# A change to a kernel

A Trainium2 kernel in Tile for eight cores. Each change is traced through the code before it is run; then its result is given, and at the end why.

## The inputs

From the reference program:

~~~python
kernel_name = 'mk_seq_postln_d2_jaxref_r8_34c032'
~~~

The reference program's inputs, by name, type and shape, before any split over the cores:

~~~text
L0_attn_hidden_states: bfloat16 [2, 512, 512]
L0_attn_Wq: bfloat16 [4096, 512]
L0_attn_bq: bfloat16 [4096]
L0_attn_Wk: bfloat16 [1024, 512]
L0_attn_bk: bfloat16 [1024]
L0_attn_Wv: bfloat16 [1024, 512]
L0_attn_bv: bfloat16 [1024]
L0_attn_Wo: bfloat16 [512, 4096]
L0_attn_M: bfloat16 [8, 128, 128]
L0_attn_z: bfloat16 [8, 128]
L0_ffn_w_gate: bfloat16 [1376, 512]
L0_ffn_w_up: bfloat16 [1376, 512]
L0_ffn_w_down: bfloat16 [512, 1376]
L1_attn_Wqkv: bfloat16 [512, 384]
L1_attn_bqkv: bfloat16 [384]
L1_attn_Wo: bfloat16 [128, 512]
L1_attn_bo: bfloat16 [512]
L1_ffn_w_gate: bfloat16 [1376, 512]
L1_ffn_w_up: bfloat16 [1376, 512]
L1_ffn_w_down: bfloat16 [512, 1376]
~~~

## The kernel

This version passes the check below.

~~~python
import concourse.bass as bass
from concourse import mybir
from concourse.masks import make_identity
A = mybir.AluOpType
AF = mybir.ActivationFunctionType
BF = mybir.dt.bfloat16
F32 = mybir.dt.float32
ALL = ("core_a", "core_b", "hbm")
TRUNC = 0.5 - 2.0**-16
MAGIC = 1.5 * 2.0**23
def input_shard_spec():
    return {
        "L0_attn_Wq": (ALL, None),
        "L0_attn_bq": (ALL,),
        "L0_attn_Wo": (None, ALL),
        "L0_attn_M": (ALL, None, None),
        "L0_attn_z": (ALL, None),
        "L0_ffn_w_gate": (ALL, None),
        "L0_ffn_w_up": (ALL, None),
        "L0_ffn_w_down": (ALL, None),
        "L1_ffn_w_gate": (ALL, None),
        "L1_ffn_w_up": (ALL, None),
        "L1_ffn_w_down": (ALL, None),
    }
def kernel(tc, ins, outs):
    nc = tc.nc
    V, S, G, T, SP = nc.vector, nc.scalar, nc.gpsimd, nc.tensor, nc.sync
    out = outs[0]
    with tc.sbuf_pool(name="sb", bufs=1) as sb, tc.psum_pool(
        name="tp", bufs=2
    ) as tpp, tc.psum_pool(name="acc", bufs=6) as accp:
        def tile(shape, dt, name):
            return sb.tile(shape, dt, name=name)
        def section(*sends):
            sems = [(tc.alloc_semaphore(s[0] + "_r"), tc.alloc_semaphore(s[0] + "_l")) for s in sends]
            done = {}
            for (rs, ls), s in zip(sems, sends):
                done[rs, 16] = [s[1]]
                done[ls, 16] = [s[3]]
            with tc.tile_critical(done=done):
                for (rs, ls), (name, dst, dst_ap, src, src_ap, kw) in zip(sems, sends):
                    G.remote_dma_broadcast_einops(dst_ap, src_ap, remote_sem=rs, local_sem=ls, **kw)
        def acc(name):
            return accp.tile([128, 512], F32, name=name, tag="acc")
        def tp():
            return tpp.tile([128, 1024], BF, name="tpt", tag="tp")
        def vcopy(o, i):
            V.tensor_copy(o, i)
        def scopy(o, i):
            S.activation(o, i, AF.Copy)
        xall = tile([128, 8, 512], BF, "xall")
        wq = tile([128, 512], BF, "wq")
        wo = tile([128, 4, 512], BF, "wo")
        m_sb = tile([128, 128], BF, "m_sb")
        z_sb = tile([128, 1], BF, "z_sb")
        bq_sb = tile([128, 1], BF, "bq_sb")
        wn = {}
        for layer in (0, 1):
            for nm in ("gate", "up"):
                wn[layer, nm] = tile([86, 2, 512], BF, f"w{layer}{nm}")
            wn[layer, "down"] = tile([64, 1376], BF, f"w{layer}down")
        wqkv = tile([128, 4, 384], BF, "wqkv")
        wo1 = tile([128, 512], BF, "wo1")
        bqk = tile([128, 2], BF, "bqk")
        bv = tile([128, 128], BF, "bv")
        bo = tile([128, 512], BF, "bo")
        xr = ins["L0_attn_hidden_states"][:, :, :].flatten_outer_dims().rearrange("(r p) c -> p r c", p=128)
        SP.dma_start(out=xall[:, 0:2, :], in_=xr[:, 0:2, :])
        S.dma_start(out=wq[:], in_=ins["L0_attn_Wq"][0:128, :])
        SP.dma_start(out=xall[:, 2:4, :], in_=xr[:, 2:4, :])
        S.dma_start(out=xall[:, 4:6, :], in_=xr[:, 4:6, :])
        SP.dma_start(out=xall[:, 6:8, :], in_=xr[:, 6:8, :])
        S.dma_start(out=bq_sb[:], in_=ins["L0_attn_bq"][0:128].unsqueeze(1))
        S.dma_start(out=z_sb[:], in_=ins["L0_attn_z"][:, :].rearrange("o d -> d o"))
        SP.dma_start(out=m_sb[:], in_=ins["L0_attn_M"][0])
        SP.dma_start(out=wo[:], in_=ins["L0_attn_Wo"][:, :].rearrange("(t p) c -> p t c", p=128))
        def load_ffn(layer):
            for nm in ("gate", "up"):
                SP.dma_start(out=wn[layer, nm][:], in_=ins[f"L{layer}_ffn_w_{nm}"][:, :].rearrange("(a p) c -> p a c", p=86))
            SP.dma_start(out=wn[layer, "down"][:], in_=ins[f"L{layer}_ffn_w_down"][:, :])
        load_ffn(0)
        WO = tile([128, 8, 512], BF, "WO")
        WGU = {}
        WD = {}
        for layer in (0, 1):
            for nm in ("gate", "up"):
                WGU[layer, nm] = tile([128, 4 * 1376 + 32], BF, f"W{layer}{nm}")
            WD[layer] = [tile([128, 8, 6, 64], BF, f"W{layer}downA"), tile([128, 8, 5, 64], BF, f"W{layer}downB")]
        KV = tile([128, 8, 256], BF, "KV")
        RT = tile([128, 8, 128], BF, "RT")
        OUT = tile([128, 8, 512], BF, "OUT")
        wjunk = tile([128, 16], BF, "wjunk")
        WJ = tile([128, 8, 16], BF, "WJ")
        zeros = tile([128, 512], BF, "zeros")
        V.memset(zeros[:], 0.0)
        G.memset(wjunk[:], 0.0)
        ident = tile([128, 128], BF, "ident")
        make_identity(nc, ident[:])
        mhalf = tile([128, 1], F32, "mhalf")
        dum = tile([128, 1], F32, "dum")
        V.memset(mhalf[:], -0.5)
        V.memset(dum[:], 0.0)
        with tc.manual_schedule():
            def table(f):
                S.activation(dum[:], dum[:], f)
            def warm(n):
                p = acc("warm")
                for _ in range(n):
                    T.matmul(p[:], zeros[:, 0:128], zeros[:], start=True, stop=True)
            table(AF.Exp)
            for layer in (0, 1):
                for nm in ("gate", "up"):
                    G.memset(WGU[layer, nm][:, 4 * 1376 :], 0.0)
            section(("warm", WJ, WJ[:], wjunk, wjunk[:], dict(repeat="R p f -> S p R f")))
            warm(8)
            def transpose4(src, dst, evac):
                p = tp()
                for k in range(4):
                    T.transpose(p[:, k * 128 : (k + 1) * 128], src[:, k * 128 : (k + 1) * 128], ident[:])
                evac(dst, p[:, 0:512])
            def prep_gu(layer, nm, evac):
                src = wn[layer, nm]
                p = tp()
                for k in range(4):
                    for a in range(2):
                        T.transpose(p[:, k * 172 + a * 86 : k * 172 + (a + 1) * 86],
                                    src[:, a, k * 128 : (k + 1) * 128], ident[0:86, 0:86])
                st = tile([128, 688], BF, f"s{layer}{nm}")
                evac(st[:], p[:, 0:688])
                dst = WGU[layer, nm]
                return (f"g{layer}{nm}", dst, dst[:, 0 : 4 * 1376].rearrange("p (k r j) -> p k r j", k=4, r=8), st, st[:],
                        dict(repeat="R p (k j) -> S p k R j", sizes={"k": 4}))
            def prep_d(layer, evac):
                src = wn[layer, "down"]
                p = tp()
                for c in range(11):
                    n = 128 if c < 10 else 96
                    T.transpose(p[0:n, c * 64 : (c + 1) * 64], src[:, c * 128 : c * 128 + n], ident[0:64, 0:64])
                sa = tile([128, 384], BF, f"s{layer}da")
                sb_ = tile([128, 320], BF, f"s{layer}db")
                G.memset(sb_[64:128, 256:320], 0.0)
                evac(sa[:], p[:, 0:384])
                evac(sb_[:, 0:256], p[:, 384:640])
                evac(sb_[0:96, 256:320], p[0:96, 640:704])
                return [(f"d{layer}{i}", w, w[:].rearrange("p r c j -> p r (c j)"), s, s[:], dict(repeat="R p f -> S p R f"))
                        for i, (w, s) in enumerate(zip(WD[layer], (sa, sb_)))]
            wqT = tile([128, 512], BF, "wqT")
            xT = tile([128, 4, 1024], BF, "xT")
            bqf = tile([128, 1], F32, "bqf")
            sig = tile([128, 1024], BF, "sig")
            def x_transpose(j, evac):
                p = tp()
                for k in range(4):
                    for a in range(2):
                        T.transpose(p[:, k * 256 + a * 128 : k * 256 + (a + 1) * 128],
                                    xall[:, 2 * j + a, k * 128 : (k + 1) * 128], ident[:])
                evac(xT[:, :, j * 256 : (j + 1) * 256], p[:].rearrange("p (k t) -> p k t", k=4))
            def q_half(half):
                pq = acc("pq")
                for k in range(4):
                    T.matmul(pq[:], wqT[:, k * 128 : (k + 1) * 128], xT[:, k, half * 512 : (half + 1) * 512],
                             start=(k == 0), stop=(k == 3))
                e = tile([128, 512], F32, f"e{half}")
                r = tile([128, 512], F32, f"r{half}")
                S.activation(e[:], pq[:], AF.Exp, bias=bqf[:])
                V.tensor_scalar(r[:], pq[:], bqf[:], 0.0, A.add, A.max)
                V.scalar_tensor_tensor(sig[:, half * 512 : (half + 1) * 512], e[:], 1.0, r[:], A.min, A.add)
            def num_half(half):
                pden = acc("pden")
                pn = acc("pn")
                for c in range(4):
                    T.matmul(pden[:, c : c + 1], sig[:, half * 512 + c * 128 : half * 512 + (c + 1) * 128], z_sb[:],
                             start=True, stop=True)
                for c in range(4):
                    T.matmul(pn[:, c * 128 : (c + 1) * 128], sig[:, half * 512 + c * 128 : half * 512 + (c + 1) * 128],
                             m_sb[:], start=True, stop=True)
                den = tile([128, 4], F32, f"den{half}")
                V.tensor_scalar(den[:], pden[:, 0:4], 1e-6, None, A.add)
                V.reciprocal(den[:], den[:])
                ret = tile([128, 4, 128], BF, f"ret{half}")
                V.tensor_tensor(ret[:], pn[:].rearrange("p (h e) -> p h e", h=4),
                                den[:].unsqueeze(2).broadcast_to((128, 4, 128)), A.mult)
                return ret
            retT = tile([128, 1024], BF, "retT")
            x_transpose(0, vcopy)
            transpose4(wq, wqT[:], scopy)
            x_transpose(1, vcopy)
            vcopy(bqf[:], bq_sb[:])
            q_half(0)
            x_transpose(2, scopy)
            x_transpose(3, scopy)
            q_half(1)
            ret0 = num_half(0)
            ret1 = num_half(1)
            pwo = acc("pwo")
            for t in range(4):
                for g in range(4):
                    T.matmul(pwo[:, t * 128 : (t + 1) * 128], wo[:, t, g * 128 : (g + 1) * 128], ident[:],
                             start=(g == 0), stop=(g == 3))
            woT = tile([128, 512], BF, "woT")
            scopy(woT[:], pwo[:])
            transpose4(ret0[:].rearrange("p h e -> p (h e)"), retT[:, 0:512], scopy)
            transpose4(ret1[:].rearrange("p h e -> p (h e)"), retT[:, 512:1024], vcopy)
            sends = [
                ("wo", WO, WO[:], woT, woT[:], dict(repeat="R p f -> S p R f")),
                ("a2a", RT, RT[:], retT, retT[:].rearrange("p (s t) -> p s t", s=8), dict(rearrange="R p S t -> S p R t")),
                prep_gu(0, "gate", scopy),
                prep_gu(0, "up", vcopy),
                *prep_d(0, scopy),
            ]
            section(*sends)
            pid = T.snap(T.partition_id())
            po = acc("po")
            T.matmul(po[:], ident[:], xall[:, bass.ds(pid, 1), :], start=True, stop=False)
            for h in range(8):
                T.matmul(po[:], RT[:, h, :], WO[:, h, :], start=False, stop=(h == 7))
            def layer_norm(y, name):
                st = tile([128, 6], F32, name + "st")
                mv = tile([128, 2], F32, name + "mv")
                rs = tile([128, 1], F32, name + "rs")
                xb = tile([128, 512], BF, name + "xb")
                V.bn_stats(st[:], y[:])
                V.bn_aggr(mv[:], st[:])
                V.tensor_scalar(rs[:], mv[:, 1:2], 1e-5, None, A.add)
                G.tensor_tensor(rs[:], rs[:], mhalf[:], A.pow)
                V.tensor_scalar(xb[:], y[:], mv[:, 0:1], rs[:], A.subtract, A.mult)
                return xb, mv, rs
            def residual(y, mv, rs, name):
                xf = tile([128, 512], F32, name)
                V.tensor_scalar(xf[:], y[:], mv[:, 0:1], rs[:], A.subtract, A.mult)
                return xf
            x1b, mv1, rs1 = layer_norm(po, "l0")
            table(AF.Silu)
            for t in (wn[1, "gate"], wn[1, "up"], wn[1, "down"], wqkv, wo1, bqk, bv, bo):
                V.memset(t[0:1, 0:1] if len(t.shape) == 2 else t[0:1, 0, 0:1], 0.0)
            load_ffn(1)
            SP.dma_start(out=wqkv[:], in_=ins["L1_attn_Wqkv"][:, :].rearrange("(t p) c -> p t c", p=128))
            SP.dma_start(out=bqk[:], in_=ins["L1_attn_bqkv"][0:256].rearrange("(a d) -> d a", d=128))
            SP.dma_start(out=bv[:], in_=ins["L1_attn_bqkv"][256:384].partition_broadcast(128))
            SP.dma_start(out=wo1[:], in_=ins["L1_attn_Wo"][:, :])
            SP.dma_start(out=bo[:], in_=ins["L1_attn_bo"][:].partition_broadcast(128))
            GROUPS = ((0, 2), (2, 5), (5, 8), (8, 11))
            def ffn(layer, xb, mid=None):
                xT = tile([128, 512], BF, f"xT{layer}")
                transpose4(xb, xT[:], vcopy)
                if mid is not None:
                    mid()
                inter = tile([128, 11, 128], BF, f"inter{layer}")
                qs = []
                def finish(g):
                    q, s, n, io = qs[g]
                    V.scalar_tensor_tensor(q[:, 0:n], s[:, 0:n], -TRUNC, q[:, 0:n], A.mult, A.add)
                    V.tensor_scalar(q[:, 0:n], q[:, 0:n], MAGIC, MAGIC + 127.0, A.add, A.min)
                    V.tensor_scalar(io, q[:, 0:n], MAGIC - 128.0, MAGIC, A.max, A.subtract)
                for g, (c0, c1) in enumerate(GROUPS):
                    n = 128 * (c1 - c0)
                    ps = {}
                    for nm in ("gate", "up"):
                        w = WGU[layer, nm]
                        p = ps[nm] = acc("p" + nm)
                        for c in range(c0, c1):
                            for k in range(4):
                                T.matmul(p[:, (c - c0) * 128 : (c - c0 + 1) * 128],
                                         w[:, k * 1376 + c * 128 : k * 1376 + (c + 1) * 128],
                                         xT[:, k * 128 : (k + 1) * 128], start=(k == 0), stop=(k == 3))
                    sg = tile([128, 384], F32, f"sg{g}")
                    S.activation(sg[:, 0:n], ps["gate"][:, 0:n], AF.Silu, scale=1.0 / 128 if layer == 0 else 1.0)
                    io = inter[:, c0:c1, :].rearrange("p c t -> p (c t)")
                    if layer == 1:
                        V.tensor_tensor(io, ps["up"][:, 0:n], sg[:, 0:n], A.mult)
                    else:
                        q = tile([128, 384], F32, f"q{g}")
                        s = tile([128, 384], F32, f"sn{g}")
                        V.tensor_tensor(q[:, 0:n], ps["up"][:, 0:n], sg[:, 0:n], A.mult)
                        S.activation(s[:, 0:n], q[:, 0:n], AF.Sign)
                        qs.append((q, s, n, io))
                        if g:
                            finish(g - 1)
                if layer == 0:
                    finish(len(GROUPS) - 1)
                pd = acc("pd")
                for c in range(11):
                    n = 128 if c < 10 else 96
                    w = WD[layer][0][0:n, :, c, :] if c < 6 else WD[layer][1][0:n, :, c - 6, :]
                    T.matmul(pd[:], inter[0:n, c, :], w, start=(c == 0), stop=(c == 10))
                return pd
            res = {}
            def mid0():
                res["x1f"] = residual(po, mv1, rs1, "x1f")
            pd = ffn(0, x1b, mid0)
            table(AF.Exp)
            sn = tile([128, 512], F32, "sn")
            dq = tile([128, 512], F32, "dq")
            y1 = tile([128, 512], F32, "y1")
            S.activation(sn[:], pd[:], AF.Sign)
            V.scalar_tensor_tensor(dq[:], sn[:], -TRUNC / 128, pd[:], A.mult, A.add)
            V.tensor_scalar(dq[:], dq[:], 128.0, MAGIC, A.mult, A.add)
            V.tensor_scalar(dq[:], dq[:], MAGIC + 127.0, MAGIC - 128.0, A.min, A.max)
            V.scalar_tensor_tensor(y1[:], dq[:], -MAGIC, res["x1f"][:], A.add, A.add)
            w1 = [prep_gu(1, "gate", scopy), prep_gu(1, "up", scopy), *prep_d(1, scopy)]
            section(w1[0])
            x2b, mv2, rs2 = layer_norm(y1, "l1")
            x2T = tile([128, 512], BF, "x2T")
            transpose4(x2b, x2T[:], vcopy)
            pk = acc("pk")
            for k in range(4):
                T.matmul(pk[:, 0:128], wqkv[:, k, 128:256], x2T[:, k * 128 : (k + 1) * 128], start=(k == 0), stop=(k == 3))
            pv = acc("pv")
            for k in range(4):
                T.matmul(pv[:, 0:128], x2T[:, k * 128 : (k + 1) * 128], wqkv[:, k, 256:384], start=(k == 0), stop=(k == 3))
            pqq = acc("pqq")
            for k in range(4):
                T.matmul(pqq[:, 0:128], wqkv[:, k, 0:128], x2T[:, k * 128 : (k + 1) * 128], start=(k == 0), stop=(k == 3))
            kv = tile([128, 256], BF, "kv")
            qT = tile([128, 128], BF, "qT")
            bqkf = tile([128, 2], F32, "bqkf")
            V.tensor_scalar(kv[:, 0:128], pk[:, 0:128], bqk[:, 1:2], None, A.add)
            V.tensor_tensor(kv[:, 128:256], pv[:, 0:128], bv[:], A.add)
            section(("kv", KV, KV[:], kv, kv[:], dict(repeat="R p f -> S p R f")), *w1[1:])
            V.tensor_scalar(qT[:], pqq[:, 0:128], bqk[:, 0:1], None, A.add)
            x2f = residual(y1, mv2, rs2, "x2f")
            xb2 = tile([128, 512], F32, "xb2")
            V.tensor_tensor(xb2[:], x2f[:], bo[:], A.add)
            base = T.snap((T.partition_id() // 4) * 4)
            psc = acc("psc")
            T.matmul(psc[:], qT[:], KV[:, bass.ds(base, 4), 0:128], start=True, stop=True)
            mx = tile([128, 1], F32, "mx")
            isq = 128.0**-0.5
            V.tensor_reduce(mx[:], psc[:], mybir.AxisListType.X, A.max)
            V.tensor_scalar(mx[:], mx[:], -isq, None, A.mult)
            P = tile([128, 512], BF, "P")
            rsum = tile([128, 1], F32, "rsum")
            S.activation(P[:], psc[:], AF.Exp, bias=mx[:], scale=isq, accum_out=rsum[:])
            table(AF.Silu)
            V.reciprocal(rsum[:], rsum[:])
            PT = tile([128, 512], BF, "PT")
            transpose4(P, PT[:], vcopy)
            pav = acc("pav")
            for k in range(4):
                T.matmul(pav[:, 0:128], KV[:, bass.ds(base + k, 1), 128:256], PT[:, k * 128 : (k + 1) * 128],
                         start=(k == 0), stop=(k == 3))
            oT = tile([128, 128], BF, "oT")
            vcopy(oT[:], pav[:, 0:128])
            pao = acc("pao")
            T.matmul(pao[:], oT[:], wo1[:], start=True, stop=True)
            y2 = tile([128, 512], F32, "y2")
            V.scalar_tensor_tensor(y2[:], pao[:], rsum[:], xb2[:], A.mult, A.add)
            x3b, mv3, rs3 = layer_norm(y2, "l2")
            def mid1():
                res["x3f"] = residual(y2, mv3, rs3, "x3f")
            pd = ffn(1, x3b, mid1)
            y3 = tile([128, 512], F32, "y3")
            V.tensor_tensor(y3[:], pd[:], res["x3f"][:], A.add)
            ob, _, _ = layer_norm(y3, "l3")
            section(("fin", OUT, OUT[:], ob, ob[:], dict(repeat="R p f -> S p R f")))
            of = out[:, :, :].flatten_outer_dims().rearrange("(r p) f -> p r f", p=128)
            SP.dma_start(out=of, in_=OUT[:])
~~~

## The check

Each version is built for the chip and then run in the instruction-level simulator with its race detector on. The run must end, and the outputs must be finite and agree with the reference within bounds. A version can fail by a data race, a semaphore race, a deadlock, NaN or inf, wrong values, a read of memory that it has not written, or a refusal by the build. The simulator fills memory that was never written with NaN and refuses most reads of bytes that still belong to an earlier tile. Tile gives a tile its slot at its first write; tiles of one tag take their slots in the order in which the code first writes them, while other ready work may be reordered; a deadlock over slots is found when the kernel is built.

## Change 1, to the kernel above

~~~diff
--- before.py
+++ after.py
@@ -31,15 +31,13 @@
     ) as tpp, tc.psum_pool(name="acc", bufs=6) as accp:
         def tile(shape, dt, name):
             return sb.tile(shape, dt, name=name)
-        def section(*sends):
-            sems = [(tc.alloc_semaphore(s[0] + "_r"), tc.alloc_semaphore(s[0] + "_l")) for s in sends]
-            done = {}
-            for (rs, ls), s in zip(sems, sends):
-                done[rs, 16] = [s[1]]
-                done[ls, 16] = [s[3]]
-            with tc.tile_critical(done=done):
-                for (rs, ls), (name, dst, dst_ap, src, src_ap, kw) in zip(sems, sends):
-                    G.remote_dma_broadcast_einops(dst_ap, src_ap, remote_sem=rs, local_sem=ls, **kw)
+        class Gathered:
+            def __init__(self, name, dst, dst_ap, src_ap, **kw):
+                self.dst = dst
+                self.sem = tc.alloc_semaphore(name)
+                G.remote_dma_broadcast_einops(dst_ap, src_ap, remote_sem=self.sem, **kw)
+            def wait(self, eng, sixteen):
+                eng.wait_ge(self.sem, sixteen, synchronizes=[eng.lower_ap(self.dst[:])])
         def acc(name):
             return accp.tile([128, 512], F32, name=name, tag="acc")
         def tp():
@@ -53,7 +51,7 @@
         wo = tile([128, 4, 512], BF, "wo")
         m_sb = tile([128, 128], BF, "m_sb")
         z_sb = tile([128, 1], BF, "z_sb")
-        bq_sb = tile([128, 1], BF, "bq_sb")
+        bq_sb = tile([2, 128], BF, "bq_sb")
         wn = {}
         for layer in (0, 1):
             for nm in ("gate", "up"):
@@ -64,14 +62,19 @@
         bqk = tile([128, 2], BF, "bqk")
         bv = tile([128, 128], BF, "bv")
         bo = tile([128, 512], BF, "bo")
+        zeros = tile([128, 512], BF, "zeros")
+        ones = tile([2, 512], BF, "ones")
+        V.memset(bq_sb[:], 1.0)
+        V.memset(zeros[:], 0.0)
+        V.memset(ones[:], 1.0)
         xr = ins["L0_attn_hidden_states"][:, :, :].flatten_outer_dims().rearrange("(r p) c -> p r c", p=128)
         SP.dma_start(out=xall[:, 0:2, :], in_=xr[:, 0:2, :])
-        S.dma_start(out=wq[:], in_=ins["L0_attn_Wq"][0:128, :])
+        SP.dma_start(out=wq[:], in_=ins["L0_attn_Wq"][0:128, :])
         SP.dma_start(out=xall[:, 2:4, :], in_=xr[:, 2:4, :])
         S.dma_start(out=xall[:, 4:6, :], in_=xr[:, 4:6, :])
         SP.dma_start(out=xall[:, 6:8, :], in_=xr[:, 6:8, :])
-        S.dma_start(out=bq_sb[:], in_=ins["L0_attn_bq"][0:128].unsqueeze(1))
-        S.dma_start(out=z_sb[:], in_=ins["L0_attn_z"][:, :].rearrange("o d -> d o"))
+        SP.dma_start(out=bq_sb[0:1, :], in_=ins["L0_attn_bq"][0:128].unsqueeze(0))
+        SP.dma_start(out=z_sb[:], in_=ins["L0_attn_z"][:, :].rearrange("o d -> d o"))
         SP.dma_start(out=m_sb[:], in_=ins["L0_attn_M"][0])
         SP.dma_start(out=wo[:], in_=ins["L0_attn_Wo"][:, :].rearrange("(t p) c -> p t c", p=128))
         def load_ffn(layer):
@@ -91,12 +94,14 @@
         OUT = tile([128, 8, 512], BF, "OUT")
         wjunk = tile([128, 16], BF, "wjunk")
         WJ = tile([128, 8, 16], BF, "WJ")
-        zeros = tile([128, 512], BF, "zeros")
-        V.memset(zeros[:], 0.0)
+        t16 = T.to_reg(16)
+        sp16 = SP.to_reg(16)
         G.memset(wjunk[:], 0.0)
         ident = tile([128, 128], BF, "ident")
         make_identity(nc, ident[:])
         mhalf = tile([128, 1], F32, "mhalf")
+        minus1 = tile([128, 1], F32, "minus1")
+        V.memset(minus1[:], -1.0)
         dum = tile([128, 1], F32, "dum")
         V.memset(mhalf[:], -0.5)
         V.memset(dum[:], 0.0)
@@ -111,8 +116,8 @@
             for layer in (0, 1):
                 for nm in ("gate", "up"):
                     G.memset(WGU[layer, nm][:, 4 * 1376 :], 0.0)
-            section(("warm", WJ, WJ[:], wjunk, wjunk[:], dict(repeat="R p f -> S p R f")))
-            warm(8)
+            gWJ = Gathered("warm", WJ, WJ[:], wjunk[:], repeat="R p f -> S p R f")
+            warm(10)
             def transpose4(src, dst, evac):
                 p = tp()
                 for k in range(4):
@@ -128,8 +133,8 @@
                 st = tile([128, 688], BF, f"s{layer}{nm}")
                 evac(st[:], p[:, 0:688])
                 dst = WGU[layer, nm]
-                return (f"g{layer}{nm}", dst, dst[:, 0 : 4 * 1376].rearrange("p (k r j) -> p k r j", k=4, r=8), st, st[:],
-                        dict(repeat="R p (k j) -> S p k R j", sizes={"k": 4}))
+                return lambda: Gathered(f"g{layer}{nm}", dst, dst[:, 0 : 4 * 1376].rearrange("p (k r j) -> p k r j", k=4, r=8),
+                                        st[:], repeat="R p (k j) -> S p k R j", sizes={"k": 4})
             def prep_d(layer, evac):
                 src = wn[layer, "down"]
                 p = tp()
@@ -142,11 +147,11 @@
                 evac(sa[:], p[:, 0:384])
                 evac(sb_[:, 0:256], p[:, 384:640])
                 evac(sb_[0:96, 256:320], p[0:96, 640:704])
-                return [(f"d{layer}{i}", w, w[:].rearrange("p r c j -> p r (c j)"), s, s[:], dict(repeat="R p f -> S p R f"))
+                return [lambda i=i, w=w, s=s: Gathered(f"d{layer}{i}", w, w[:].rearrange("p r c j -> p r (c j)"), s[:],
+                                                       repeat="R p f -> S p R f")
                         for i, (w, s) in enumerate(zip(WD[layer], (sa, sb_)))]
             wqT = tile([128, 512], BF, "wqT")
             xT = tile([128, 4, 1024], BF, "xT")
-            bqf = tile([128, 1], F32, "bqf")
             sig = tile([128, 1024], BF, "sig")
             def x_transpose(j, evac):
                 p = tp()
@@ -157,14 +162,13 @@
                 evac(xT[:, :, j * 256 : (j + 1) * 256], p[:].rearrange("p (k t) -> p k t", k=4))
             def q_half(half):
                 pq = acc("pq")
+                T.matmul(pq[:], bq_sb[:], ones[:], start=True, stop=False)
                 for k in range(4):
                     T.matmul(pq[:], wqT[:, k * 128 : (k + 1) * 128], xT[:, k, half * 512 : (half + 1) * 512],
-                             start=(k == 0), stop=(k == 3))
+                             start=False, stop=(k == 3))
                 e = tile([128, 512], F32, f"e{half}")
-                r = tile([128, 512], F32, f"r{half}")
-                S.activation(e[:], pq[:], AF.Exp, bias=bqf[:])
-                V.tensor_scalar(r[:], pq[:], bqf[:], 0.0, A.add, A.max)
-                V.scalar_tensor_tensor(sig[:, half * 512 : (half + 1) * 512], e[:], 1.0, r[:], A.min, A.add)
+                S.activation(e[:], pq[:], AF.Exp, bias=minus1[:])
+                V.scalar_tensor_tensor(sig[:, half * 512 : (half + 1) * 512], e[:], 1.0, pq[:], A.min, A.max)
             def num_half(half):
                 pden = acc("pden")
                 pn = acc("pn")
@@ -178,17 +182,20 @@
                 V.tensor_scalar(den[:], pden[:, 0:4], 1e-6, None, A.add)
                 V.reciprocal(den[:], den[:])
                 ret = tile([128, 4, 128], BF, f"ret{half}")
-                V.tensor_tensor(ret[:], pn[:].rearrange("p (h e) -> p h e", h=4),
-                                den[:].unsqueeze(2).broadcast_to((128, 4, 128)), A.mult)
+                if half == 0:
+                    for c in range(4):
+                        S.activation(ret[:, c, :], pn[:, c * 128 : (c + 1) * 128], AF.Copy, scale=den[:, c : c + 1])
+                else:
+                    V.tensor_tensor(ret[:], pn[:].rearrange("p (h e) -> p h e", h=4),
+                                    den[:].unsqueeze(2).broadcast_to((128, 4, 128)), A.mult)
                 return ret
             retT = tile([128, 1024], BF, "retT")
             x_transpose(0, vcopy)
             transpose4(wq, wqT[:], scopy)
             x_transpose(1, vcopy)
-            vcopy(bqf[:], bq_sb[:])
+            x_transpose(2, scopy)
             q_half(0)
-            x_transpose(2, scopy)
-            x_transpose(3, scopy)
+            x_transpose(3, vcopy)
             q_half(1)
             ret0 = num_half(0)
             ret1 = num_half(1)
@@ -199,21 +206,23 @@
                              start=(g == 0), stop=(g == 3))
             woT = tile([128, 512], BF, "woT")
             scopy(woT[:], pwo[:])
-            transpose4(ret0[:].rearrange("p h e -> p (h e)"), retT[:, 0:512], scopy)
-            transpose4(ret1[:].rearrange("p h e -> p (h e)"), retT[:, 512:1024], vcopy)
-            sends = [
-                ("wo", WO, WO[:], woT, woT[:], dict(repeat="R p f -> S p R f")),
-                ("a2a", RT, RT[:], retT, retT[:].rearrange("p (s t) -> p s t", s=8), dict(rearrange="R p S t -> S p R t")),
-                prep_gu(0, "gate", scopy),
-                prep_gu(0, "up", vcopy),
-                *prep_d(0, scopy),
-            ]
-            section(*sends)
+            transpose4(ret0[:].rearrange("p h e -> p (h e)"), retT[:, 0:512], vcopy)
+            transpose4(ret1[:].rearrange("p h e -> p (h e)"), retT[:, 512:1024], scopy)
+            gWO = Gathered("wo", WO, WO[:], woT[:], repeat="R p f -> S p R f")
+            gRT = Gathered("a2a", RT, RT[:], retT[:].rearrange("p (s t) -> p s t", s=8), rearrange="R p S t -> S p R t")
+            arrivals = {}
+            for nm, evac in (("gate", scopy), ("up", vcopy)):
+                arrivals[0, nm] = prep_gu(0, nm, evac)()
+            arrivals[0, "down"] = [f() for f in prep_d(0, scopy)]
             pid = T.snap(T.partition_id())
+            base = T.snap((T.partition_id() // 4) * 4)
             po = acc("po")
             T.matmul(po[:], ident[:], xall[:, bass.ds(pid, 1), :], start=True, stop=False)
+            gWO.wait(T, t16)
+            gRT.wait(T, t16)
             for h in range(8):
                 T.matmul(po[:], RT[:, h, :], WO[:, h, :], start=False, stop=(h == 7))
+            warm(7)
             def layer_norm(y, name):
                 st = tile([128, 6], F32, name + "st")
                 mv = tile([128, 2], F32, name + "mv")
@@ -258,6 +267,8 @@
                     for nm in ("gate", "up"):
                         w = WGU[layer, nm]
                         p = ps[nm] = acc("p" + nm)
+                        if g == 0:
+                            arrivals[layer, nm].wait(T, t16)
                         for c in range(c0, c1):
                             for k in range(4):
                                 T.matmul(p[:, (c - c0) * 128 : (c - c0 + 1) * 128],
@@ -281,6 +292,8 @@
                 pd = acc("pd")
                 for c in range(11):
                     n = 128 if c < 10 else 96
+                    if c in (0, 6):
+                        arrivals[layer, "down"][c // 6].wait(T, t16)
                     w = WD[layer][0][0:n, :, c, :] if c < 6 else WD[layer][1][0:n, :, c - 6, :]
                     T.matmul(pd[:], inter[0:n, c, :], w, start=(c == 0), stop=(c == 10))
                 return pd
@@ -298,7 +311,7 @@
             V.tensor_scalar(dq[:], dq[:], MAGIC + 127.0, MAGIC - 128.0, A.min, A.max)
             V.scalar_tensor_tensor(y1[:], dq[:], -MAGIC, res["x1f"][:], A.add, A.add)
             w1 = [prep_gu(1, "gate", scopy), prep_gu(1, "up", scopy), *prep_d(1, scopy)]
-            section(w1[0])
+            arrivals[1, "gate"] = w1[0]()
             x2b, mv2, rs2 = layer_norm(y1, "l1")
             x2T = tile([128, 512], BF, "x2T")
             transpose4(x2b, x2T[:], vcopy)
@@ -316,12 +329,14 @@
             bqkf = tile([128, 2], F32, "bqkf")
             V.tensor_scalar(kv[:, 0:128], pk[:, 0:128], bqk[:, 1:2], None, A.add)
             V.tensor_tensor(kv[:, 128:256], pv[:, 0:128], bv[:], A.add)
-            section(("kv", KV, KV[:], kv, kv[:], dict(repeat="R p f -> S p R f")), *w1[1:])
+            gKV = Gathered("kv", KV, KV[:], kv[:], repeat="R p f -> S p R f")
+            arrivals[1, "up"] = w1[1]()
+            arrivals[1, "down"] = [f() for f in w1[2:]]
             V.tensor_scalar(qT[:], pqq[:, 0:128], bqk[:, 0:1], None, A.add)
             x2f = residual(y1, mv2, rs2, "x2f")
             xb2 = tile([128, 512], F32, "xb2")
             V.tensor_tensor(xb2[:], x2f[:], bo[:], A.add)
-            base = T.snap((T.partition_id() // 4) * 4)
+            gKV.wait(T, t16)
             psc = acc("psc")
             T.matmul(psc[:], qT[:], KV[:, bass.ds(base, 4), 0:128], start=True, stop=True)
             mx = tile([128, 1], F32, "mx")
@@ -345,6 +360,7 @@
             T.matmul(pao[:], oT[:], wo1[:], start=True, stop=True)
             y2 = tile([128, 512], F32, "y2")
             V.scalar_tensor_tensor(y2[:], pao[:], rsum[:], xb2[:], A.mult, A.add)
+            warm(7)
             x3b, mv3, rs3 = layer_norm(y2, "l2")
             def mid1():
                 res["x3f"] = residual(y2, mv3, rs3, "x3f")
@@ -352,6 +368,8 @@
             y3 = tile([128, 512], F32, "y3")
             V.tensor_tensor(y3[:], pd[:], res["x3f"][:], A.add)
             ob, _, _ = layer_norm(y3, "l3")
-            section(("fin", OUT, OUT[:], ob, ob[:], dict(repeat="R p f -> S p R f")))
+            gOUT = Gathered("fin", OUT, OUT[:], ob[:], repeat="R p f -> S p R f")
+            gWJ.wait(SP, sp16)
+            gOUT.wait(SP, sp16)
             of = out[:, :, :].flatten_outer_dims().rearrange("(r p) f -> p r f", p=128)
             SP.dma_start(out=of, in_=OUT[:])
~~~

### Trace

1. The diff in order.
- `section` becomes class `Gathered`: one semaphore per send, no `local_sem`, no `tile_critical`, and an explicit `wait(eng, sixteen)`.
- `bq_sb` goes from [128,1] to [2,128]. `zeros` moves up, `ones` [2,512] is new, and memsets are added.
- Several loads move from S to SP.
- Registers `t16` and `sp16` and tile `minus1` [128,1] F32 are new.
- Warm-up: `gWJ`, and `warm(10)`.
- `prep_gu` and `prep_d` return lambdas.
- `q_half` takes a bias matmul; `bqf` and `r` are gone.
- `num_half(0)` evacuates on S.
- The x transposes are reordered and two evacuation engines are swapped.
- Sends are issued singly. `base` moves up. Waits are added on T before the readers of RT, WO, WGU, WD and KV.
- Two `warm(7)` calls are added (tag "acc").
- The end waits on SP for `gWJ` and `gOUT`.

2. Does every reader of a gathered buffer still stand behind an arrival? The old `done` map tied `dst` to (rs,16) and `src` to (ls,16).
- `RT` and `WO` are read only by T, in `for h in range(8)`, after `gWO.wait(T, t16)` and `gRT.wait(T, t16)`.
- `WGU[layer, nm]` is read by T. The wait runs at g=0, once for gate and once for up; groups 1 to 3 follow on the same queue.
- `WD`: c=0 waits on index 0//6=0 and c=6 on 6//6=1. c=0..5 read half A and c=6..10 read half B, so each wait precedes its half.
- `KV` is read by `psc` and `pav`, both on T after `gKV.wait`.
- `OUT` is read by SP's DMA, which is issued after `gOUT.wait(SP, sp16)`. The Trainium skill says that semaphore waits happen on the issuing sequencer before a DMA is dispatched.
No consumer on another engine remains, so every reader is covered.

3. Can a wait be met by the wrong increments? Each `Gathered` allocates its own semaphore, with distinct names: warm, wo, a2a, g0gate, g0up, d00, d01, g1gate, g1up, d10, d11, kv, fin. Each gets one broadcast per core. The target is 16, the same full arrival count the old `done[rs, 16]` used with the same eight-core patterns. The Trainium skill warns about two DMAs in flight sharing one semaphore; here each semaphore serves one buffer filled once and has one waiting engine. Closed.

4. What did dropping `local_sem` guard? It guarded the reuse of the source.
- `wjunk`, `woT`, `retT`, each `s{layer}{nm}`, `s{layer}da`, `s{layer}db`, `kv` and `ob` are separate names in a bufs=1 pool.
- None is rewritten after its send. `sb_` is memset and evacuated before its lambda runs; `kv` gets both halves before `gKV`; `ob` is written once.
So no later write meets an unfinished source read. At the end every core waits for all shares of `fin`. Whether the builder accepts the call without `local_sem` does not show in the printed lines.

5. Could a remote write meet an earlier local access of the destination? The only local write into one is `G.memset(WGU[layer, nm][:, 4 * 1376 :], 0.0)`, columns 5504 to 5535. The sends fill 0 to 5503. The last read, k=3 and c=10, spans 4128+1280=5408 to 5535, so it needs both; the memset is a local write that Tile orders before the matmul, and the wait covers the rest. Each destination is filled once, so no second round overwrites a reader.

6. Is the activation still the same function? `bq_sb` is memset to 1.0 over both rows, then row 0 is loaded; both are tracked writes to one tile. The matmul with K=2 against `ones` adds bq+1, so pq = x+1 where x includes the bias. `start=True` is on this matmul and `start=False` on all four k, with stop at k=3. `e = exp(pq - 1) = exp(x)`, then max(min(e,1), x+1). For x=2: max(1,3)=3, and the old form gave 1+2=3. For x=-1: max(0.368,0)=0.368, and the old form gave 0.368. Since exp(x) ≥ 1+x, the identity holds everywhere. The rounding of x+1 in fp32 is far below bf16.

7. Are the new operands legal? `V.scalar_tensor_tensor(sig, e, 1.0, pq)` has one PSUM tensor input, and the Trainium skill allows VectorE at most one. S and V both read the bank of `pq`, but V needs `e`, so it follows S. The S Copy with `scale=den[:, c : c + 1]` uses a [128,1] F32 pointer scale, which the Trainium skill lists for ACTIVATE; its PSUM slices are 128 fp32 wide. The four writes fill all of `ret0` before `transpose4` reads it. `minus1` is written by V's memset before the Exp reads it.

8. Slots of tag "tp", two: x0, wq, x1, x2, x3. x1 takes x0's (V copy), x2 takes wq's (S copy), x3 takes x1's (V copy). V's queue there runs x0, x1, sig0, x3. sig0 needs `e0` from S, which needs pq0; T issues pq0 before x3's transposes, and S's x2 evacuation precedes exp0. No cycle. `q_half(0)` reads xT columns 0 to 511, which j=0 and j=1 fill; `q_half(1)` follows x3.

9. Slots of tag "acc", six: warm, pq, pq, pden, pn, pden, then pn takes the first warm's slot, pwo takes pq0's and po takes pq1's. The next `warm` takes pden0's. It is written by T only, needs no reader, and is released after its matmuls. po stays live until `mid0`, which runs before the FFN groups. The second `warm(7)` follows pao, with psc and pav already read. No write of a later tile needs a slot whose release lies behind it on T.

10. Can the new waits hang across cores? G's order is gWJ, gWO, gRT, gate0, up0, the sb_ memset, d00, d01, then `pow` for l0. All these sources come from G's own memsets and from V, S and T work issued before T reaches `gWO.wait`. Layer 1's gate is sent before l1, and kv, up and down before `gKV.wait`. Each core sends before it waits, so no ring forms. SP's two waits stand after all its loads.

11. Space: `r0` and `r1` (4 KiB per partition) go; `ones` (1 KiB) and small tiles come. The total shrinks.

12. Weighing: nothing found leads to a failure. The riskiest access is T's read of `WD` and `WGU` while other cores write them; `arrivals[layer, nm].wait(T, t16)` and the c in (0, 6) waits close it. What remains is the builder's handling of a send without `local_sem`, which no line contradicts. The forecast is a pass.

Verdict before the run: it passes the check (chance of passing: 79 in 100).

### Result

The version passed the check.

## Why change 1 passed

A near version failed with a semaphore race:

~~~text
concourse.bass_interp.WorkerRaceCondition: Worker process crashed during simulation: 1 (exit code 1), 2 (exit code 1), 3 (exit code 1), 4 (exit code 1), 5 (exit code 1), 6 (exit code 1), 7 (exit code 1), 8 (exit code 1)
Worker 1 raised bass_rust.SemaphoreRace: Pool (I-1505) clears semaphore 101:warm from 16 to 0 but is not ordered after these increments of it, which may then land after it:
core 0 (I-174) (incremented it to 2)
core 1 (I-174) (incremented it to 4)
core 5 (I-174) (incremented it to 6)
core 7 (I-174) (incremented it to 8)
core 4 (I-174) (incremented it to 10)
core 6 (I-174) (incremented it to 12)
core 2 (I-174) (incremented it to 14)
core 3 (I-174) (incremented it to 16)
[cut]
~~~

From that version to this one:

~~~diff
--- before.py
+++ after.py
@@ -117,5 +117,5 @@
                 for nm in ("gate", "up"):
                     G.memset(WGU[layer, nm][:, 4 * 1376 :], 0.0)
-            Gathered("warm", WJ, WJ[:], wjunk[:], repeat="R p f -> S p R f")
+            gWJ = Gathered("warm", WJ, WJ[:], wjunk[:], repeat="R p f -> S p R f")
             warm(10)
             def transpose4(src, dst, evac):
@@ -370,4 +370,5 @@
             ob, _, _ = layer_norm(y3, "l3")
             gOUT = Gathered("fin", OUT, OUT[:], ob[:], repeat="R p f -> S p R f")
+            gWJ.wait(SP, sp16)
             gOUT.wait(SP, sp16)
             of = out[:, :, :].flatten_outer_dims().rearrange("(r p) f -> p r f", p=128)
~~~

The old `done[rs, 16]` and `done[ls, 16]` entries left with `section`. What replaces the `done[rs, 16]` entries is a bare `self.sem = tc.alloc_semaphore(name)` raised by all eight cores, plus whatever explicit `wait` the kernel writes.

The place most easily broken is the warm-up send. Nothing reads `WJ`, so no data dependency asks for a wait on its semaphore. In the near version the object was discarded: `Gathered("warm", WJ, WJ[:], wjunk[:], ...)`. Its message names that semaphore: a Pool instruction "clears semaphore 101:warm from 16 to 0 but is not ordered after these increments of it". The eight listed increments take it to 2, 4, and so on to 16. The value had reached 16 in that run; what was missing was an order between arrival and the clear.

The passing version keeps the object as `gWJ` and adds `gWJ.wait(SP, sp16)`, which orders a local instruction after all eight increments and before the clear.

Every other semaphore is awaited at 16 too: wo, a2a and kv on T, the layer 0 and 1 gate, up and both down halves inside `ffn`, and fin on SP. Each such wait on T also stands before the first matmul that reads its buffer. The rule that a clear must be ordered after the increments comes from the message.

On a chip. No chip run of this version is shown, and a pass in the simulator leaves that open.

The trace in hindsight. The forecast was right. Steps 2 and 3 together decide the data side, but the trace never asked what orders a semaphore's clear after its remote increments; the near version failed exactly there. Step 10 only mentions that SP has two waits and checks them for a hang.

Step 9's slot count holds: warm, pq, pq, pden, pn and pden fill the six slots, then the second pn takes the first warm's slot, pwo takes pq0's and po takes pq1's. Step 1's list leaves out that `x_transpose(3, ...)` also moves from `scopy` to `vcopy`, beside the swap of the two `retT` evacuations; step 8 has it right. Step 11 says "`r0` and `r1` (4 KiB per partition) go": 2 × 512 × 4 bytes is 4 KiB, correct.

The result settles step 4's doubt that the build accepts a send without `local_sem`.

To carry over. When sends that were tied to counts by a `done` map become bare sends with explicit waits, check that every allocated semaphore has a wait for its full count, including that of a warm-up send whose buffer nobody reads, because its clear must be ordered after the remote increments.
